# A change to a kernel

A Trainium2 kernel in raw Bass for eight cores. Each change is traced through the code before it is run; then its result is given, and at the end why.

## The inputs

From the reference program:

~~~python
kernel_name = 'mk_seq_postln_d1_jaxref_2048_0b6d9c'
~~~

The reference program's inputs, by name, type and shape, before any split over the cores:

~~~text
L0_attn_x: float32 [4, 2048, 2048]
L0_attn_w_q: float32 [2048, 2048]
L0_attn_w_k: float32 [2048, 2048]
L0_attn_w_v: float32 [2048, 2048]
L0_attn_w_o: float32 [2048, 2048]
L0_attn_gate: float32 [1]
L0_attn_memories: float32 [4, 2048, 2048]
L0_attn_memory_norms: float32 [4, 2048]
L0_ffn_w_up: float32 [4096, 2048]
L0_ffn_w_down: float32 [2048, 4096]
~~~

## The kernel

This version passes the check below. Parts that the changes do not touch are left out, as marked.

~~~python
import math
import numpy as np
import ml_dtypes
from contextlib import ExitStack
import concourse.bass as bass
import concourse.mybir as mybir
from concourse.bass_utils import run_bass_kernel_spmd
F32 = mybir.dt.float32
BF16 = mybir.dt.bfloat16
F8 = mybir.dt.float8e4
ALU = mybir.AluOpType
AX = mybir.AxisListType
AF = mybir.ActivationFunctionType
BF = ml_dtypes.bfloat16
D = 2048
S = 2048
M4 = 4
DI = 4096
NCK = 16
NCI = 32
OWN = 1024
CH = 512
ATT_SCALE = float(128) ** -0.5
LN_EPS = 1e-5
MAGIC = 12582912.0
ATT_EPS = 1e-6
Q_EPS = 1e-5
NB8 = 8
QUNITS = ([(oc, 0) for oc in range(4)] + [(oc, 1) for oc in range(4)]
          + [(oc, lc) for oc in range(4, NCK) for lc in (0, 1)]
          + [(oc, lc) for oc in range(NCK) for lc in (2, 3)])
NQ = len(QUNITS)
NPAIR = 8
NSTEP = 16 * NPAIR
MAG_Q, MAG_KV = 32, 20
def cell_order():
    cells = [("k", 0, n) for n in range(8)] + [("v", 0, n) for n in range(16)]
    for step in range(NSTEP + 2):
        p, t = divmod(step, 16)
        if p < NPAIR - 1:
            cells += [("k", p + 1, t)] if t < 8 else [("v", p + 1, 2 * t - 16), ("v", p + 1, 2 * t - 15)]
        if step % 2 and step >= 3:
            cells.append(("o", (step - 3) // 2, 0))
    return {c: i for i, c in enumerate(cells)}
CELL = cell_order()
NA = 40
def build_program():
    nc = bass.Bass("TRN2", target_bir_lowering=False)
    dt = nc.dram_tensor
# ... lines 50 to 67 left out
    wdn8 = dt("wdn8", [4 * 128, NCI * CH], F8, kind="Internal")
# ... lines 69 to 71 left out
    with root:
        def sem(name):
            return root.enter_context(nc.semaphore(name))
        base = (int(nc.sbuf_base) + 31) // 32 * 32
        def tile(name, parts, cols, dtype, at):
            return nc.alloc_sbuf_tensor_at(name, [parts, cols], dtype, offset=base + at)
        idb = tile("idb", 128, 128, BF16, 212544)
        onerf = tile("onerf", 1, 128, F32, 212000)
        onecf = tile("onecf", 128, 1, F32, 211968)
        gb = tile("gb", 128, 2, F32, 211680)
        wtilb = tile("wtilb", 128, M4, F32, 211648)
        coefb = tile("coefb", 128, 8 * M4, F32, 211520)
        rr = tile("rr", 1, 16, F32, 211456)
        swupb = tile("swupb", 128, 1, F32, 211424)
        swdnb = tile("swdnb", 128, 1, F32, 211392)
        thrup = tile("thrup", 128, 1, F32, 211360)
        thrdn = tile("thrdn", 128, 1, F32, 211328)
        swpart = tile("swpart", 128, 128, F32, 210816)
        swr = tile("swr", 1, 8, F32, 210464)
        mntf = tile("mntf", 128, NCK * M4, F32, 210176)
# ... lines 92 to 112 left out
        pt = [tile("pt0", 128, 16 * 256, BF16, 81920), tile("pt1", 128, 16 * 256, BF16, 90112)]
        pp = [tile("pp%d" % i, 128, S, BF16, 163840 + 4096 * i) for i in range(3)]
        sigT = tile("sigT", 128, NCK * OWN, BF16, 131072)
        scrB1 = tile("scrB1", 128, 2048, F32, 163840)
        scrB2 = tile("scrB2", 128, 2048, F32, 172032)
        membuf = [tile("membuf0", 128, M4 * NCK * 256, BF16, 0),
                  tile("membuf1", 128, M4 * NCK * 256, BF16, 32768)]
        mtok = [tile("mtok0", 128, 8 * 256, BF16, 65536), tile("mtok1", 128, 8 * 256, BF16, 69632)]
        wstA = [tile("wstA0", 128, 2048, F32, 180224), tile("wstA1", 128, 2048, F32, 188416)]
        tnbA = tile("tnbA", 128, 2048, BF16, 196608)
        toutA = [tile("toutA0", 128, 2048, F8, 200704), tile("toutA1", 128, 2048, F8, 202752)]
        wstB = [tile("wstB0", 128, 1024, F32, 114688), tile("wstB1", 128, 1024, F32, 118784)]
        tnbB = tile("tnbB", 128, 1024, BF16, 122880)
        toutB = [tile("toutB0", 128, 1024, F8, 124928), tile("toutB1", 128, 1024, F8, 125952)]
        wos = [tile("wos%d" % i, 128, NCK * CH, BF16, 16384 * i) for i in range(4)]
        yb = [tile("yb0", 128, D, F32, 180224), tile("yb1", 128, D, F32, 188416)]
        mag = tile("mag", 128, D, F32, 196608)
# ... lines 130 to 133 left out
        wdn = [tile("wdn%d" % u, 128, NCI * CH, F8, at) for u, at in enumerate((65536, 81920, 114688, 98304))]
# ... lines 135 to 138 left out
        rqT = [tile("rqT%d" % ss, 128, DI, BF16, 8192 * ss) for ss in range(8)]
        yd = [tile("yd%d" % i, 128, D, F32, 131072 + 8192 * i) for i in range(4)]
        magc = tile("magc", 128, 1, F32, 208896)
        swupb = tile("swupb", 128, 1, F32, 208928)
        swdnb = tile("swdnb", 128, 1, F32, 208960)
        thrup = tile("thrup", 128, 1, F32, 208992)
        thrdn = tile("thrdn", 128, 1, F32, 209024)
        st1 = tile("st1", 128, 48, F32, 209056)
        mv1 = tile("mv1", 128, 16, F32, 209248)
        mv2 = tile("mv2", 128, 16, F32, 209312)
        pm = tile("pm", 128, 16, F32, 209376)
        c8 = [tile("c8_%d" % i, 128, 8, F32, 209440 + 32 * i) for i in range(17)]
        (ve1, sd1, rs1, nb1, mx1, qs1, f1, rm2, hm2, ih2, s2c, hh2, f2, ve2, sd2, rs2, nb2) = c8
        ps_all = root.enter_context(nc.psum_tensor("ps_all", [128, 4096], F32))
        ps = [ps_all[:, i * 512:(i + 1) * 512] for i in range(8)]
        psb_all = ps_all.bitcast(BF16)
        psb = [psb_all[:, i * 1024:(i + 1) * 1024] for i in range(8)]
        v_own, s_own = sem("v_own"), sem("s_own")
        owned = {"v": 0, "s": 0}
        def vset(ins):
            owned["v"] += 1
            ins.then_inc(v_own, 1)
            nc.vector.wait_ge(v_own, owned["v"])
        def sset(ins):
            owned["s"] += 1
            ins.then_inc(s_own, 1)
            nc.scalar.wait_ge(s_own, owned["s"])
# ... lines 166 to 175 left out
        s_mm, mx_v, p_s, n_v, tb_mm, pt_ev = (
            sem(n) for n in ("s_mm", "mx_v", "p_s", "n_v", "tb_mm", "pt_ev"))
        ac_mm, ac_ev = sem("ac_mm"), sem("ac_ev")
        g_sig, g_mm, g_v, sw_red = (sem(n) for n in ("g_sig", "g_mm", "g_v", "sw_red"))
        sg_all = sem("sg_all")
        rel_mm, rel_v, rel_exp, wt_v, wt_mm = (sem(n) for n in ("rel_mm", "rel_v", "rel_exp", "wt_v", "wt_mm"))
        rawt_mm, coef_v = sem("rawt_mm"), sem("coef_v")
        m_mm, m_s, m_v = (sem(n) for n in ("m_mm", "m_s", "m_v"))
        swred_v, swsum_mm, swsc_v, swbc_mm, sw_v = (
            sem(n) for n in ("swred_v", "swsum_mm", "swsc_v", "swbc_mm", "sw_v"))
        t_mm, t_ev = sem("t_mm"), sem("t_ev")
        wa_in, wa_st = [sem("wa_in0"), sem("wa_in1")], [sem("wa_st0"), sem("wa_st1")]
        wb_in, wb_st = [sem("wb_in0"), sem("wb_in1")], [sem("wb_st0"), sem("wb_st1")]
        ta_v, tb_v = sem("ta_v"), sem("tb_v")
        wo_in = [sem("wo_in%d" % i) for i in range(4)]
        wu_in = [sem("wu_in%d" % i) for i in range(8)]
        wd_in = [sem("wd_in%d" % i) for i in range(4)]
# ... lines 193 to 195 left out
        cell_mm, cell_ev = sem("cell_mm"), sem("cell_ev")
# ... lines 197 to 201 left out
        WO, UP, DN = 0, 32, 96
        def bank_of(c):
            return 2 + c % 6
        NB = 2 * (64 - NA)
        def piece(i):
            if i < 32:
                j, c = divmod(i, 4)
                return wup8, wupB, j, c * 2048
            u, c = divmod(i - 32, 8)
            return wdn8, wdnB, u, c * 2048
        def pieces_a(n):
            return max(0, min(NA, NA * (n - 2) // 54))
        def pieces_b(n):
            return min(NB, NB * n // 58)
        areas, last_in, before = [], {0: -1, 1: -1}, []
        for step in range(NSTEP):
            j = step % 8
# ... lines 219 to 223 left out
        def scores(step):
            n = 128 * (step % 8 + 1)
            if len(areas[step]) == 2:
                return ps_all[:, 0:2048].rearrange("p (w c) -> p w c", w=2)[:, :, 0:n]
            a = areas[step][0] * 1024
            return ps_all[:, a:a + 1024].rearrange("p (w c) -> p w c", w=2)[:, :, 0:n]
        pieces_of, piece_end = [], []
        for step in range(NSTEP):
# ... lines 232 to 236 left out
        def pool_program(g):
            def chunk(lc):
                for dq in range(4):
                    g.dma_start(xTb[:, lc * 8192 + dq * 2048: lc * 8192 + (dq + 1) * 2048],
                                xB.ap()[lc * 128:(lc + 1) * 128, dq * 2048:(dq + 1) * 2048]
                                ).then_inc(x_in[lc] if lc else x0_in[dq], 16)
            def query_weights(oc):
                g.dma_start(wq[oc][:], wqB.ap()[oc * 128:(oc + 1) * 128, :]).then_inc(wq_in[oc], 16)
# ... lines 245 to 281 left out
            for ht in range(4):
# ... lines 283 to 285 left out
                                woB.ap()[ht * 128:(ht + 1) * 128, dq * 2048:(dq + 1) * 2048]
                                ).then_inc(wo_in[ht], 16)
                if ht == 1:
                    g.wait_ge(ta_v, NA)
                    for b in range(2):
                        g.dma_start(yb[b][:], x_own.ap()[b * 128:(b + 1) * 128, :]).then_inc(xr_in[b], 16)
            g.wait_ge(wa_st[0], 16 * (NA // 2))
            g.wait_ge(wa_st[1], 16 * (NA // 2))
            for j in range(6):
                if j == 4:
                    g.wait_ge(m_v, 64)
                g.dma_start(wup[j][:], wup8.ap()[j * 128:(j + 1) * 128, :]).then_inc(wu_in[j], 16)
            def keep(b):
                g.wait_ge(x2_s, b + 1)
                g.dma_start(x2d.ap()[b * 128:(b + 1) * 128, :], yb[b % 2][:]).then_inc(x2_st[b % 2], 16)
# ... lines 301 to 307 left out
            for j in (6, 7):
                g.dma_start(wup[j][:], wup8.ap()[j * 128:(j + 1) * 128, :]).then_inc(wu_in[j], 16)
            keep(7)
            g.wait_ge(cell_mm, UP + 32)
            g.dma_start(wdn[0][:], wdn8.ap()[0:128, :]).then_inc(wd_in[0], 16)
            g.wait_ge(wb_st[0], 16 * (48 - NA))
            g.wait_ge(wb_st[1], 16 * (48 - NA))
            g.wait_ge(cell_mm, UP + 48)
            g.dma_start(wdn[1][:, 0:8192], wdn8.ap()[128:256, 0:8192]).then_inc(wd_in[1], 16)
            g.wait_ge(tb_v, NB)
            g.wait_ge(wb_st[0], 16 * (NB // 2))
            g.wait_ge(wb_st[1], 16 * (NB // 2))
            g.dma_start(wdn[2][:], wdn8.ap()[256:384, :]).then_inc(wd_in[2], 16)
            g.wait_ge(cell_mm, DN)
            g.dma_start(wdn[1][:, 8192:16384], wdn8.ap()[128:256, 8192:16384]).then_inc(wd_in[1], 16)
            g.wait_ge(x2_st[0], 64)
            g.wait_ge(x2_st[1], 64)
            g.dma_start(yd[0][:], x2d.ap()[0:128, :]).then_inc(x2_in[0], 16)
            g.dma_start(wdn[3][:], wdn8.ap()[384:512, :]).then_inc(wd_in[3], 16)
            for ss in range(1, 8):
# ... lines 328 to 330 left out
        def sync_program(sy):
# ... lines 332 to 340 left out
            for i in range(128):
# ... lines 342 to 347 left out
                else:
                    rb, chb = divmod(i - 64, 16)
                    part = wdnB.ap()[rb * 128:(rb + 1) * 128, chb * 1024:(chb + 1) * 1024]
                sy.dma_start(swst[buf][:], part).then_inc(sw_in[buf], 16)
            sy.wait_ge(n_v, NSTEP)
            sy.wait_ge(sw_red, 128)
            def fetch_a(i):
                kept, given, row, col = piece(i)
                sy.dma_start(wstA[i % 2][:], given.ap()[row * 128:(row + 1) * 128, col:col + 2048]
                             ).then_inc(wa_in[i % 2], 16)
            fetch_a(0)
            fetch_a(1)
            for i in range(NA):
                kept, given, row, col = piece(i)
                sy.wait_ge(ta_v, i + 1)
                sy.dma_start(kept.ap()[row * 128:(row + 1) * 128, col:col + 2048], toutA[i % 2][:]
                             ).then_inc(wa_st[i % 2], 16)
                if i + 2 < NA:
                    fetch_a(i + 2)
            def fetch_b(i):
                kept, given, row, col = piece(NA + i // 2)
                c0 = col + 1024 * (i % 2)
                sy.dma_start(wstB[i % 2][:], given.ap()[row * 128:(row + 1) * 128, c0:c0 + 1024]
                             ).then_inc(wb_in[i % 2], 16)
            sy.wait_ge(cell_mm, UP)
            fetch_b(0)
            fetch_b(1)
            for i in range(NB):
                kept, given, row, col = piece(NA + i // 2)
                c0 = col + 1024 * (i % 2)
                sy.wait_ge(tb_v, i + 1)
                sy.dma_start(kept.ap()[row * 128:(row + 1) * 128, c0:c0 + 1024], toutB[i % 2][:]
                             ).then_inc(wb_st[i % 2], 16)
                if i + 2 < NB:
                    fetch_b(i + 2)
            for ss in range(8):
                sy.wait_ge(ob_s, ss + 1)
                sy.dma_start(out.ap()[ss * 128:(ss + 1) * 128, :], yd[ss % 4][:]).then_inc(out_st[ss % 4], 16)
            for i in range(4):
                sy.wait_ge(out_st[i], 32)
        def tensor_program(t):
            t.wait_ge(mn_in, 16)
            def raw(n):
                oc, lc = QUNITS[n]
                t.wait_ge(q_ev, n + 1)
                t.matmul(ps[6 + lc][0:M4, 0:CH], mntb[:, oc * M4:(oc + 1) * M4], sig[n % 3][:],
                         start=(oc == 0), stop=(oc == NCK - 1)).then_inc(raw_mm, 1)
# ... lines 395 to 409 left out
            def free_cell(cell):
                i = CELL[cell]
                if i >= 2:
                    t.wait_ge(ac_ev, i - 1)
                return ps[4 + i % 2]
            def keys(p, n):
                hip, st = divmod(n, 4)
                t.wait_ge(k_in, 16 * (p + 1))
                dst = free_cell(("k", p, n))
                for dc in range(NCK):
                    mm = t.matmul(dst[:, 0:CH], kw[:, dc * 256 + hip * 128: dc * 256 + hip * 128 + 128],
                                  xTb[:, st * 8192 + dc * CH: st * 8192 + (dc + 1) * CH],
                                  start=(dc == 0), stop=(dc == NCK - 1))
                mm.then_inc(ac_mm, 1)
            def values(p, kb):
                t.wait_ge(v_in, 16 * (p + 1))
                dst = free_cell(("v", p, kb))
                c0 = (kb // 4) * 8192 + (kb % 4) * 128
                for dc in range(NCK):
                    mm = t.matmul(dst[:, 0:256], xTb[:, c0 + dc * CH: c0 + dc * CH + 128],
                                  vw[:, dc * 256:(dc + 1) * 256], start=(dc == 0), stop=(dc == NCK - 1))
                mm.then_inc(ac_mm, 1)
# ... lines 432 to 473 left out
            def weights_turned(step):
                n = 128 * (step % 8 + 1)
                t.wait_ge(n_v, step + 1)
                for b, s0, s1 in pieces_of[step]:
                    if b >= 2:
                        t.wait_ge(pt_ev, b - 1)
                    for s_ in range(s0, s1):
                        c0 = (s_ % 2) * n + (s_ // 2) * 128
                        mm = t.transpose(psb[6 + b % 2][:, (s_ - s0) * 128:(s_ - s0 + 1) * 128],
                                         pp[step % 3][:, c0:c0 + 128], idb[:])
                    mm.then_inc(tb_mm, 1)
            def outputs(i):
                h, two = divmod(i, 4)
                p = h // 2
                step = 2 * i + 1
                t.wait_ge(pt_ev, piece_end[step])
                dst = free_cell(("o", i, 0))
                blocks = 4 * two + 4
                for s_ in range(blocks):
                    kb = (s_ % 2) * 8 + s_ // 2
                    c0 = 0 if s_ < blocks - 2 else 128
                    mm = t.matmul(dst[:, c0:256], vv[p % 2][:, kb * 256 + (h % 2) * 128: kb * 256 + (h % 2) * 128 + 128],
                                  pt[i % 2][:, s_ * 256 + c0:(s_ + 1) * 256],
                                  start=(s_ == 0), stop=(s_ == blocks - 1))
                mm.then_inc(ac_mm, 1)
# ... lines 499 to 509 left out
                    weights_turned(step - 1)
                if step % 2 and step >= 3:
                    outputs((step - 3) // 2)
            t.wait_ge(pt_ev, piece_end[-1])
            t.wait_ge(swred_v, 1)
            t.matmul(ps[6][0:1, 0:1], pm[:, 0:1], onecf[:, 0:1], start=True, stop=True)
            t.matmul(ps[6][0:1, 1:2], pm[:, 1:2], onecf[:, 0:1], start=True, stop=True).then_inc(swsum_mm, 1)
            t.wait_ge(sig_in, 256)
            t.wait_ge(p_s, NSTEP)
            def turned(oc):
                t.wait_ge(m_v, 8 * (oc // 2 + 1))
                if oc == 0:
                    t.wait_ge(ac_ev, len(CELL))
                if oc >= 2:
                    t.wait_ge(t_ev, oc - 1)
                for ss in range(8):
                    c0 = ss * 256 + (oc % 2) * 128
                    mm = t.transpose(psb[4 + oc % 2][:, ss * 128:(ss + 1) * 128],
                                     mtok[(oc // 2) % 2][:, c0:c0 + 128], idb[:])
                mm.then_inc(t_mm, 1)
            for et in range(8):
                buf = et % 2
                t.wait_ge(mem_in[buf], 64 * (et // 2 + 1))
                for ss in range(8):
# ... lines 534 to 541 left out
                                          membuf[buf][:, (m * NCK + dc) * 256:(m * NCK + dc + 1) * 256],
                                          start=(dc == 0), stop=(dc == NCK - 1))
                    mm.then_inc(m_mm, 1)
                    if n == 1:
                        t.wait_ge(swsc_v, 1)
                        t.matmul(ps[7][:, 0:4], onerf[:, :], swr[0:1, 2:6], start=True, stop=True
                                 ).then_inc(swbc_mm, 1)
                    if et and ss in (2, 5):
                        turned(2 * et - 2 + (ss == 5))
            turned(14)
            turned(15)
            t.wait_ge(t_ev, 16)
            def cell_bank(c):
                if c >= 6:
                    t.wait_ge(cell_ev, c - 5)
                return ps[bank_of(c)]
            def x_turned(ss):
                t.wait_ge(xq_v, ss + 1)
                for h2 in range(2):
                    i = 2 * ss + h2
                    if i >= 2:
                        t.wait_ge(tr_ev, i - 1)
                    for j in range(8):
                        dc = h2 * 8 + j
                        mm = t.transpose(psb[i % 2][:, j * 128:(j + 1) * 128],
                                         xq[:, dc * 128:(dc + 1) * 128], idb[:])
                    mm.then_inc(tr_mm, 1)
# ... lines 569 to 581 left out
            def r_turned(ss, k):
                n = 4 * ss + k
                t.wait_ge(rq_v, n + 1)
                t.wait_ge(tr_ev, 16 + n - 1)
                for j in range(8):
                    mm = t.transpose(psb[n % 2][:, j * 128:(j + 1) * 128],
                                     rq[n % 2][:, j * 128:(j + 1) * 128], idb[:])
                mm.then_inc(tr_mm, 1)
# ... lines 590 to 620 left out
        def scalar_program(s):
# ... lines 622 to 630 left out
            def taken(cell):
                kind, p, n = cell
                i = CELL[cell]
                bank = ps[4 + i % 2]
                if kind == "k":
                    hip, st = divmod(n, 4)
                    dst, given = kT[p % 2][:, hip * S + st * CH: hip * S + (st + 1) * CH], bank[:, 0:CH]
                elif kind == "v":
                    dst, given = vv[p % 2][:, n * 256:(n + 1) * 256], bank[:, 0:256]
                else:
                    h, two = divmod(p, 4)
                    dst, given = lsT[:, h * OWN + two * 256: h * OWN + (two + 1) * 256], bank[:, 0:256]
                s.wait_ge(ac_mm, i + 1)
                s.activation(dst, given, AF.Copy).then_inc(ac_ev, 1)
            def weights_taken(step):
                i, half = divmod(step, 2)
                for b, s0, s1 in pieces_of[step]:
                    s.wait_ge(tb_mm, b + 1)
                    if i >= 2:
                        s.wait_ge(ac_mm, CELL["o", i - 2, 0] + 1)
                    dst = pt[i % 2][:, s0 * 256:s1 * 256].rearrange("p (c w) -> p c w", w=256)
                    s.activation(dst[:, :, half * 128:(half + 1) * 128],
                                 psb[6 + b % 2][:, 0:(s1 - s0) * 128].rearrange("p (c w) -> p c w", w=128), AF.Copy
                                 ).then_inc(pt_ev, 1)
            def rel_weights():
                s.wait_ge(rel_v, 1)
                s.activation(rr[0:1, 9:13], rr[0:1, 5:9], AF.Exp).then_inc(rel_exp, 1)
# ... lines 658 to 663 left out
            for step in range(NSTEP + 3):
# ... lines 665 to 667 left out
                    weights_taken(step - 2)
                if step % 2 == 0 and step >= 4:
                    taken(("o", (step - 4) // 2, 0))
                if more and u >= 8:
                    taken(("v", p + 1, 2 * u - 16))
                if step < NSTEP:
                    n = 128 * (step % 8 + 1)
# ... lines 675 to 695 left out
            def x_taken(ss):
                for h2 in range(2):
                    i = 2 * ss + h2
                    s.wait_ge(tr_mm, i + 1)
                    s.activation(xqT[:, ss * D + h2 * 1024: ss * D + (h2 + 1) * 1024],
                                 psb[i % 2][:, 0:1024], AF.Copy).then_inc(tr_ev, 1)
            s.wait_ge(wa_st[0], 16 * (NA // 2))
            s.wait_ge(wa_st[1], 16 * (NA // 2))
            for b in range(8):
                y = yb[b % 2][:]
                s.wait_ge(l1a_v, b + 1)
# ... lines 707 to 716 left out
            def r_taken(ss, k):
                n = 4 * ss + k
                s.wait_ge(tr_mm, 16 + n + 1)
                s.activation(rqT[ss][:, k * 1024:(k + 1) * 1024], psb[n % 2][:, 0:1024], AF.Copy
                             ).then_inc(tr_ev, 1)
# ... lines 722 to 739 left out
        def vector_program(v):
            def magnitude(i):
                buf = i % 4
                v.wait_ge(sw_in[buf], 16 * (i // 4 + 1))
                v.reduce_sum(swpart[:, i:i + 1], swst[buf][:], AX.X, apply_absolute_value=True
                             ).then_inc(sw_red, 1)
# ... lines 746 to 792 left out
            def divided(step):
                c = step % 4
                n = 128 * (step % 8 + 1)
                v.wait_ge(p_s, step + 1)
                vset(v.reciprocal(rden[:, c:c + 1], den[:, c:c + 1]))
                v.tensor_scalar(pp[step % 3][:, 0:2 * n], pp[step % 3][:, 0:2 * n], rden[:, c:c + 1], gb[:, 1:2],
                                ALU.mult, ALU.mult).then_inc(n_v, 1)
            for step in range(NSTEP):
                c = step % 4
                v.wait_ge(s_mm, step + 1)
                v.tensor_reduce(nmax[:, c:c + 1], scores(step), AX.XY, ALU.max, negate=True).then_inc(mx_v, 1)
                if step:
                    divided(step - 1)
                if mags < 128:
                    magnitude(mags)
                    mags += 1
            divided(NSTEP - 1)
            v.memset(magc[:], MAGIC)
            v.wait_ge(sw_red, 128)
            vset(v.reduce_sum(pm[:, 0:1], swpart[:, 0:64], AX.X))
            v.reduce_sum(pm[:, 1:2], swpart[:, 64:128], AX.X).then_inc(swred_v, 1)
            def gated(oc):
                cols = slice(oc * OWN, (oc + 1) * OWN)
                v.wait_ge(t_mm, oc + 1)
                v.scalar_tensor_tensor(lsT[:, cols], psb[4 + oc % 2][:, 0:1024], gb[:, 0:1], lsT[:, cols],
                                       ALU.mult, ALU.add).then_inc(t_ev, 1)
            def thresholds():
                v.wait_ge(swsum_mm, 1)
                vset(v.tensor_copy(swr[0:1, 0:2], ps[6][0:1, 0:2]))
                vset(v.tensor_scalar(swr[0:1, 2:4], swr[0:1, 0:2], 1.0 / (D * DI), Q_EPS, ALU.mult, ALU.max))
                v.tensor_single_scalar(swr[0:1, 4:6], swr[0:1, 2:4], 0.5, ALU.mult).then_inc(swsc_v, 1)
                v.wait_ge(swbc_mm, 1)
                for dst, j in ((swupb, 0), (swdnb, 1), (thrup, 2)):
                    v.tensor_copy(dst[:], ps[7][:, j:j + 1])
                v.tensor_copy(thrdn[:], ps[7][:, 3:4]).then_inc(sw_v, 1)
                v.wait_ge(sw_v, 1)
            def ternary_a(i):
                thr = thrup if i < 32 else thrdn
                v.wait_ge(wa_in[i % 2], 16 * (i // 2 + 1))
                if i:
                    v.wait_ge(ta_v, i)
                vset(v.tensor_scalar(tnbA[:], wstA[i % 2][:], -1.0, thr[:, 0:1], ALU.mult, ALU.is_gt))
                if i >= 2:
                    v.wait_ge(wa_st[i % 2], 16 * (i // 2))
                v.scalar_tensor_tensor(toutA[i % 2][:], wstA[i % 2][:], thr[:, 0:1], tnbA[:],
                                       ALU.is_gt, ALU.subtract, saturate=False).then_inc(ta_v, 1)
            def ternary_b(i):
                v.wait_ge(wb_in[i % 2], 16 * (i // 2 + 1))
                if i:
                    v.wait_ge(tb_v, i)
                vset(v.tensor_scalar(tnbB[:], wstB[i % 2][:], -1.0, thrdn[:, 0:1], ALU.mult, ALU.is_gt))
                if i >= 2:
                    v.wait_ge(wb_st[i % 2], 16 * (i // 2))
                v.scalar_tensor_tensor(toutB[i % 2][:], wstB[i % 2][:], thrdn[:, 0:1], tnbB[:],
                                       ALU.is_gt, ALU.subtract, saturate=False).then_inc(tb_v, 1)
            for n in range(64):
                et, ss = divmod(n, 8)
                grp, off = 2 * (ss % 2), 512 * (n % 2)
                if n == 1:
                    thresholds()
                v.wait_ge(m_s, n + 1)
                v.scalar_tensor_tensor(scrB2[:, off:off + 256], ps[grp][:, 256:512],
                                       coefb[:, ss * M4 + 1:ss * M4 + 2], scrB1[:, off:off + 256],
# ... lines 856 to 861 left out
                v.tensor_add(mtok[et % 2][:, ss * 256:(ss + 1) * 256],
                             scrB2[:, off:off + 256], scrB2[:, off + 256:off + 512]).then_inc(m_v, 1)
                if et and ss in (3, 6):
                    gated(2 * et - 2 + (ss == 6))
                for i in range(pieces_a(n), pieces_a(n + 1)):
                    ternary_a(i)
            gated(14)
            gated(15)
            def wo_cell(ss, ht):
                c = WO + 4 * ss + ht
                y = yb[ss % 2][:, ht * CH:(ht + 1) * CH]
                if ht == 0:
                    v.wait_ge(xr_in[ss % 2], 16 * (ss // 2 + 1))
                v.wait_ge(cell_mm, c + 1)
                v.tensor_tensor(y, ps[bank_of(c)], y, ALU.add).then_inc(cell_ev, 1)
                v.wait_ge(cell_ev, c + 1)
                s0 = (ss % 2) * 24 + ht * 6
                vset(v.bn_stats(st1[:, s0:s0 + 6], y))
            def ln1_moments(b):
                vset(v.bn_aggr(mv1[:, 2 * b:2 * b + 2], st1[:, (b % 2) * 24:(b % 2) * 24 + 24]))
                v.tensor_single_scalar(ve1[:, b:b + 1], mv1[:, 2 * b + 1:2 * b + 2], LN_EPS, ALU.add
                                       ).then_inc(l1a_v, 1)
            def ln1_scale(b):
                v.wait_ge(l1_s, b + 1)
                vset(v.reciprocal(rs1[:, b:b + 1], sd1[:, b:b + 1]))
                v.tensor_scalar(nb1[:, b:b + 1], mv1[:, 2 * b:2 * b + 1], -1.0, rs1[:, b:b + 1],
                                ALU.mult, ALU.mult).then_inc(l1b_v, 1)
            def x_scale(b):
                v.wait_ge(x2_s, b + 1)
                vset(v.reduce_max(mx1[:, b:b + 1], yb[b % 2][:], AX.X, apply_absolute_value=True))
                vset(v.tensor_single_scalar(mx1[:, b:b + 1], mx1[:, b:b + 1], Q_EPS, ALU.max))
                vset(v.reciprocal(qs1[:, b:b + 1], mx1[:, b:b + 1]))
                v.tensor_single_scalar(qs1[:, b:b + 1], qs1[:, b:b + 1], 127.0, ALU.mult).then_inc(l1c_v, 1)
                vset(v.tensor_scalar(f1[:, b:b + 1], mx1[:, b:b + 1], 1.0 / 127.0, swupb[:, 0:1],
                                     ALU.mult, ALU.mult))
            def x_whole(b):
                v.wait_ge(mag_s, b + 1)
                if b:
                    v.wait_ge(tr_mm, 2 * b)
                v.tensor_single_scalar(xq[:], mag[:], MAGIC, ALU.subtract).then_inc(xq_v, 1)
            def ln1_step(b, ht):
                if ht == 0:
                    ln1_scale(b)
                elif ht == 1:
                    x_scale(b)
                elif ht == 3:
                    x_whole(b)
# ... lines 909 to 914 left out
            def up_cell(ss, j):
                c = UP + 8 * ss + j
                if j == 0 and ss >= 1:
                    v.wait_ge(sq_s, 4 * ss - 4)
                    v.wait_ge(x2_st[0], 64)
                    v.wait_ge(x2_st[1], 64)
                v.wait_ge(cell_mm, c + 1)
                v.tensor_scalar(rbuf[ss][:, j * CH:(j + 1) * CH], ps[bank_of(c)], 0.0, None, ALU.max, ALU.max,
                                accum_out=pm[:, (ss % 2) * 8 + j:(ss % 2) * 8 + j + 1]).then_inc(cell_ev, 1)
            def r_scale(ss):
                one = slice(ss, ss + 1)
                v.wait_ge(cell_ev, UP + 8 * ss + 8)
                vset(v.reduce_max(rm2[:, one], pm[:, (ss % 2) * 8:(ss % 2) * 8 + 8], AX.X))
                vset(v.tensor_scalar(hm2[:, one], rm2[:, one], f1[:, one], math.sqrt(Q_EPS), ALU.mult, ALU.max))
                vset(v.reciprocal(ih2[:, one], hm2[:, one]))
                v.tensor_scalar(s2c[:, one], ih2[:, one], f1[:, one], math.sqrt(127.0), ALU.mult, ALU.mult
                                ).then_inc(s2_v, 1)
                vset(v.tensor_scalar(hh2[:, one], hm2[:, one], hm2[:, one], 1.0 / 127.0, ALU.mult, ALU.mult))
                vset(v.tensor_scalar(f2[:, one], hh2[:, one], swdnb[:, 0:1], None, ALU.mult))
            def r_whole(ss, k):
                n = 4 * ss + k
                v.wait_ge(sq_s, n + 1)
                v.wait_ge(tr_mm, 16 + max(0, n - 1))
                v.tensor_scalar(rq[n % 2][:], sq[n % 2][:], MAGIC, MAGIC, ALU.add, ALU.subtract).then_inc(rq_v, 1)
            for ss in range(8):
                for j in range(8):
                    up_cell(ss, j)
                    if ss == 0 and j < 4:
                        ln1_step(7, j)
                    if ss and 1 <= j <= 4:
                        r_whole(ss - 1, j - 1)
                    n = 8 * ss + j
                    for i in range(pieces_b(n), pieces_b(n + 1)):
                        ternary_b(i)
                r_scale(ss)
            def down_cell(ss, u):
                c = DN + 4 * ss + u
                y = yd[ss % 4][:, u * CH:(u + 1) * CH]
                if u == 0:
                    v.wait_ge(x2_in[ss % 4], 16 * (ss // 4 + 1))
                v.wait_ge(cell_mm, c + 1)
                v.scalar_tensor_tensor(y, ps[bank_of(c)], f2[:, ss:ss + 1], y, ALU.mult, ALU.add
                                       ).then_inc(cell_ev, 1)
                v.wait_ge(cell_ev, c + 1)
                s0 = (ss % 2) * 24 + u * 6
                vset(v.bn_stats(st1[:, s0:s0 + 6], y))
# ... lines 961 to 982 left out
def own_rows(h):
    return np.concatenate([np.arange(b * 128, (b + 1) * 128) for b in range(h, 16, 2)])
def _mask(h):
    p = np.arange(128)
    tri = np.where(p[None, :] <= p[:, None], 0.0, -1e9)
    other = np.full((128, 128), -1e9 if h == 0 else 0.0)
    return np.concatenate([tri, other], axis=1).astype(BF)
_CONSTS = None
def _consts():
    global _CONSTS
    if _CONSTS is None:
        _CONSTS = {
            "identb": np.eye(128, dtype=BF),
            "ident4": np.eye(4, dtype=np.float32),
            "onesrf": np.ones((1, 128), np.float32),
            "onescf": np.ones((128, 1), np.float32),
        }
    return _CONSTS
def _blocked(w, width):
    rows, cols = w.shape
    b = w.reshape(rows // 128, 128, cols // width, width).transpose(2, 1, 0, 3)
    return np.ascontiguousarray(b.reshape(cols // width * 128, rows // 128 * width))
# ... lines 1005 to 1023 left out
    for core in range(8):
# ... lines 1025 to 1033 left out
    for core in range(8):
# ... lines 1035 to 1037 left out
~~~

## The check

Each version is built for the chip and then run in the instruction-level simulator with its race detector on. The run must end, and the outputs must be finite and agree with the reference within bounds. A version can fail by a data race, a semaphore race, a deadlock, NaN or inf, wrong values, a read of memory that it has not written, or a refusal by the build. The simulator fills memory that was never written with NaN and refuses most reads of bytes that still belong to an earlier tile. The race detector takes semaphore waits and drains, with what follows from them, as order. Queue order serves between TensorE's matmuls and transposes, except in the row-tile case below; on another engine it does not order a compute instruction's write after an earlier compute instruction's read, whatever the distance. It also counts as data races, when nothing orders them, two engines on one PSUM bank and 32-partition quadrant, reads included; two matmuls from different row tiles of one tiling mode into one bank and quadrant; and two Pool instructions in which different Q7 cores both read or both write the same 16 partitions, the cores being counted from each operand's start partition. A wait on an engine's compute instruction covers its earlier compute instructions. Most reads of SBUF or PSUM bytes last written under another tensor's name are refused, padding included.

## Change 1, to the kernel above

~~~diff
--- before.py
+++ after.py
@@ -33,6 +33,7 @@
 NPAIR = 8
 NSTEP = 16 * NPAIR
 MAG_Q, MAG_KV = 32, 20
+SUM_STEP, THR_STEP, PIECE_STEP = 41, 43, 46
 def cell_order():
     cells = [("k", 0, n) for n in range(8)] + [("v", 0, n) for n in range(16)]
     for step in range(NSTEP + 2):
@@ -41,9 +42,11 @@
             cells += [("k", p + 1, t)] if t < 8 else [("v", p + 1, 2 * t - 16), ("v", p + 1, 2 * t - 15)]
         if step % 2 and step >= 3:
             cells.append(("o", (step - 3) // 2, 0))
+        if step in (SUM_STEP, THR_STEP):
+            cells.append(("w", step, 0))
     return {c: i for i, c in enumerate(cells)}
 CELL = cell_order()
-NA = 40
+NA, NP = 40, 64
 def build_program():
     nc = bass.Bass("TRN2", target_bir_lowering=False)
     dt = nc.dram_tensor
@@ -82,10 +85,6 @@
         wtilb = tile("wtilb", 128, M4, F32, 211648)
         coefb = tile("coefb", 128, 8 * M4, F32, 211520)
         rr = tile("rr", 1, 16, F32, 211456)
-        swupb = tile("swupb", 128, 1, F32, 211424)
-        swdnb = tile("swdnb", 128, 1, F32, 211392)
-        thrup = tile("thrup", 128, 1, F32, 211360)
-        thrdn = tile("thrdn", 128, 1, F32, 211328)
         swpart = tile("swpart", 128, 128, F32, 210816)
         swr = tile("swr", 1, 8, F32, 210464)
         mntf = tile("mntf", 128, NCK * M4, F32, 210176)
@@ -113,17 +112,14 @@
         pt = [tile("pt0", 128, 16 * 256, BF16, 81920), tile("pt1", 128, 16 * 256, BF16, 90112)]
         pp = [tile("pp%d" % i, 128, S, BF16, 163840 + 4096 * i) for i in range(3)]
         sigT = tile("sigT", 128, NCK * OWN, BF16, 131072)
-        scrB1 = tile("scrB1", 128, 2048, F32, 163840)
-        scrB2 = tile("scrB2", 128, 2048, F32, 172032)
+        scrB1 = tile("scrB1", 128, 1024, F32, 163840)
+        scrB2 = tile("scrB2", 128, 1024, F32, 172032)
         membuf = [tile("membuf0", 128, M4 * NCK * 256, BF16, 0),
                   tile("membuf1", 128, M4 * NCK * 256, BF16, 32768)]
         mtok = [tile("mtok0", 128, 8 * 256, BF16, 65536), tile("mtok1", 128, 8 * 256, BF16, 69632)]
-        wstA = [tile("wstA0", 128, 2048, F32, 180224), tile("wstA1", 128, 2048, F32, 188416)]
-        tnbA = tile("tnbA", 128, 2048, BF16, 196608)
-        toutA = [tile("toutA0", 128, 2048, F8, 200704), tile("toutA1", 128, 2048, F8, 202752)]
-        wstB = [tile("wstB0", 128, 1024, F32, 114688), tile("wstB1", 128, 1024, F32, 118784)]
-        tnbB = tile("tnbB", 128, 1024, BF16, 122880)
-        toutB = [tile("toutB0", 128, 1024, F8, 124928), tile("toutB1", 128, 1024, F8, 125952)]
+        wst = [tile("wst0", 128, 2048, F32, 188416), tile("wst1", 128, 2048, F32, 196608)]
+        tnb = tile("tnb", 128, 2048, BF16, 176128)
+        tout = [tile("tout0", 128, 2048, F8, 180224), tile("tout1", 128, 2048, F8, 182272)]
         wos = [tile("wos%d" % i, 128, NCK * CH, BF16, 16384 * i) for i in range(4)]
         yb = [tile("yb0", 128, D, F32, 180224), tile("yb1", 128, D, F32, 188416)]
         mag = tile("mag", 128, D, F32, 196608)
@@ -139,10 +135,8 @@
         rqT = [tile("rqT%d" % ss, 128, DI, BF16, 8192 * ss) for ss in range(8)]
         yd = [tile("yd%d" % i, 128, D, F32, 131072 + 8192 * i) for i in range(4)]
         magc = tile("magc", 128, 1, F32, 208896)
-        swupb = tile("swupb", 128, 1, F32, 208928)
-        swdnb = tile("swdnb", 128, 1, F32, 208960)
-        thrup = tile("thrup", 128, 1, F32, 208992)
-        thrdn = tile("thrdn", 128, 1, F32, 209024)
+        sw4 = tile("sw4", 128, 4, F32, 208928)
+        swupb, swdnb, thrup, thrdn = (sw4[:, i:i + 1] for i in range(4))
         st1 = tile("st1", 128, 48, F32, 209056)
         mv1 = tile("mv1", 128, 16, F32, 209248)
         mv2 = tile("mv2", 128, 16, F32, 209312)
@@ -181,12 +175,10 @@
         rel_mm, rel_v, rel_exp, wt_v, wt_mm = (sem(n) for n in ("rel_mm", "rel_v", "rel_exp", "wt_v", "wt_mm"))
         rawt_mm, coef_v = sem("rawt_mm"), sem("coef_v")
         m_mm, m_s, m_v = (sem(n) for n in ("m_mm", "m_s", "m_v"))
-        swred_v, swsum_mm, swsc_v, swbc_mm, sw_v = (
-            sem(n) for n in ("swred_v", "swsum_mm", "swsc_v", "swbc_mm", "sw_v"))
+        swred_v, swsc_v, sw_s = sem("swred_v"), sem("swsc_v"), sem("sw_s")
         t_mm, t_ev = sem("t_mm"), sem("t_ev")
-        wa_in, wa_st = [sem("wa_in0"), sem("wa_in1")], [sem("wa_st0"), sem("wa_st1")]
-        wb_in, wb_st = [sem("wb_in0"), sem("wb_in1")], [sem("wb_st0"), sem("wb_st1")]
-        ta_v, tb_v = sem("ta_v"), sem("tb_v")
+        wt_in, wt_st = [sem("wt_in0"), sem("wt_in1")], [sem("wt_st0"), sem("wt_st1")]
+        th_v = sem("th_v")
         wo_in = [sem("wo_in%d" % i) for i in range(4)]
         wu_in = [sem("wu_in%d" % i) for i in range(8)]
         wd_in = [sem("wd_in%d" % i) for i in range(4)]
@@ -202,17 +194,14 @@
         WO, UP, DN = 0, 32, 96
         def bank_of(c):
             return 2 + c % 6
-        NB = 2 * (64 - NA)
         def piece(i):
             if i < 32:
                 j, c = divmod(i, 4)
                 return wup8, wupB, j, c * 2048
             u, c = divmod(i - 32, 8)
             return wdn8, wdnB, u, c * 2048
-        def pieces_a(n):
-            return max(0, min(NA, NA * (n - 2) // 54))
-        def pieces_b(n):
-            return min(NB, NB * n // 58)
+        def pieces_m(n):
+            return NA + max(0, min(NP - NA, (NP - NA) * (n - 2) // 50))
         areas, last_in, before = [], {0: -1, 1: -1}, []
         for step in range(NSTEP):
             j = step % 8
@@ -286,11 +275,11 @@
                                 woB.ap()[ht * 128:(ht + 1) * 128, dq * 2048:(dq + 1) * 2048]
                                 ).then_inc(wo_in[ht], 16)
                 if ht == 1:
-                    g.wait_ge(ta_v, NA)
+                    g.wait_ge(th_v, NP)
+                    g.wait_ge(wt_st[0], 16 * (NP // 2))
+                    g.wait_ge(wt_st[1], 16 * (NP // 2))
                     for b in range(2):
                         g.dma_start(yb[b][:], x_own.ap()[b * 128:(b + 1) * 128, :]).then_inc(xr_in[b], 16)
-            g.wait_ge(wa_st[0], 16 * (NA // 2))
-            g.wait_ge(wa_st[1], 16 * (NA // 2))
             for j in range(6):
                 if j == 4:
                     g.wait_ge(m_v, 64)
@@ -310,14 +299,9 @@
             keep(7)
             g.wait_ge(cell_mm, UP + 32)
             g.dma_start(wdn[0][:], wdn8.ap()[0:128, :]).then_inc(wd_in[0], 16)
-            g.wait_ge(wb_st[0], 16 * (48 - NA))
-            g.wait_ge(wb_st[1], 16 * (48 - NA))
+            g.dma_start(wdn[2][:], wdn8.ap()[256:384, :]).then_inc(wd_in[2], 16)
             g.wait_ge(cell_mm, UP + 48)
             g.dma_start(wdn[1][:, 0:8192], wdn8.ap()[128:256, 0:8192]).then_inc(wd_in[1], 16)
-            g.wait_ge(tb_v, NB)
-            g.wait_ge(wb_st[0], 16 * (NB // 2))
-            g.wait_ge(wb_st[1], 16 * (NB // 2))
-            g.dma_start(wdn[2][:], wdn8.ap()[256:384, :]).then_inc(wd_in[2], 16)
             g.wait_ge(cell_mm, DN)
             g.dma_start(wdn[1][:, 8192:16384], wdn8.ap()[128:256, 8192:16384]).then_inc(wd_in[1], 16)
             g.wait_ge(x2_st[0], 64)
@@ -349,37 +333,20 @@
                     rb, chb = divmod(i - 64, 16)
                     part = wdnB.ap()[rb * 128:(rb + 1) * 128, chb * 1024:(chb + 1) * 1024]
                 sy.dma_start(swst[buf][:], part).then_inc(sw_in[buf], 16)
-            sy.wait_ge(n_v, NSTEP)
             sy.wait_ge(sw_red, 128)
-            def fetch_a(i):
+            def fetch(i):
                 kept, given, row, col = piece(i)
-                sy.dma_start(wstA[i % 2][:], given.ap()[row * 128:(row + 1) * 128, col:col + 2048]
-                             ).then_inc(wa_in[i % 2], 16)
-            fetch_a(0)
-            fetch_a(1)
-            for i in range(NA):
+                sy.dma_start(wst[i % 2][:], given.ap()[row * 128:(row + 1) * 128, col:col + 2048]
+                             ).then_inc(wt_in[i % 2], 16)
+            fetch(0)
+            fetch(1)
+            for i in range(NP):
                 kept, given, row, col = piece(i)
-                sy.wait_ge(ta_v, i + 1)
-                sy.dma_start(kept.ap()[row * 128:(row + 1) * 128, col:col + 2048], toutA[i % 2][:]
-                             ).then_inc(wa_st[i % 2], 16)
-                if i + 2 < NA:
-                    fetch_a(i + 2)
-            def fetch_b(i):
-                kept, given, row, col = piece(NA + i // 2)
-                c0 = col + 1024 * (i % 2)
-                sy.dma_start(wstB[i % 2][:], given.ap()[row * 128:(row + 1) * 128, c0:c0 + 1024]
-                             ).then_inc(wb_in[i % 2], 16)
-            sy.wait_ge(cell_mm, UP)
-            fetch_b(0)
-            fetch_b(1)
-            for i in range(NB):
-                kept, given, row, col = piece(NA + i // 2)
-                c0 = col + 1024 * (i % 2)
-                sy.wait_ge(tb_v, i + 1)
-                sy.dma_start(kept.ap()[row * 128:(row + 1) * 128, c0:c0 + 1024], toutB[i % 2][:]
-                             ).then_inc(wb_st[i % 2], 16)
-                if i + 2 < NB:
-                    fetch_b(i + 2)
+                sy.wait_ge(th_v, i + 1)
+                sy.dma_start(kept.ap()[row * 128:(row + 1) * 128, col:col + 2048], tout[i % 2][:]
+                             ).then_inc(wt_st[i % 2], 16)
+                if i + 2 < NP:
+                    fetch(i + 2)
             for ss in range(8):
                 sy.wait_ge(ob_s, ss + 1)
                 sy.dma_start(out.ap()[ss * 128:(ss + 1) * 128, :], yd[ss % 4][:]).then_inc(out_st[ss % 4], 16)
@@ -510,10 +477,15 @@
                     weights_turned(step - 1)
                 if step % 2 and step >= 3:
                     outputs((step - 3) // 2)
-            t.wait_ge(pt_ev, piece_end[-1])
-            t.wait_ge(swred_v, 1)
-            t.matmul(ps[6][0:1, 0:1], pm[:, 0:1], onecf[:, 0:1], start=True, stop=True)
-            t.matmul(ps[6][0:1, 1:2], pm[:, 1:2], onecf[:, 0:1], start=True, stop=True).then_inc(swsum_mm, 1)
+                if step == SUM_STEP:
+                    t.wait_ge(swred_v, 1)
+                    dst = free_cell(("w", step, 0))
+                    t.matmul(dst[0:1, 0:1], pm[:, 0:1], onecf[:, 0:1], start=True, stop=True)
+                    t.matmul(dst[0:1, 1:2], pm[:, 1:2], onecf[:, 0:1], start=True, stop=True).then_inc(ac_mm, 1)
+                if step == THR_STEP:
+                    t.wait_ge(swsc_v, 1)
+                    dst = free_cell(("w", step, 0))
+                    t.matmul(dst[:, 0:4], onerf[:, :], swr[0:1, 2:6], start=True, stop=True).then_inc(ac_mm, 1)
             t.wait_ge(sig_in, 256)
             t.wait_ge(p_s, NSTEP)
             def turned(oc):
@@ -542,10 +514,6 @@
                                           membuf[buf][:, (m * NCK + dc) * 256:(m * NCK + dc + 1) * 256],
                                           start=(dc == 0), stop=(dc == NCK - 1))
                     mm.then_inc(m_mm, 1)
-                    if n == 1:
-                        t.wait_ge(swsc_v, 1)
-                        t.matmul(ps[7][:, 0:4], onerf[:, :], swr[0:1, 2:6], start=True, stop=True
-                                 ).then_inc(swbc_mm, 1)
                     if et and ss in (2, 5):
                         turned(2 * et - 2 + (ss == 5))
             turned(14)
@@ -637,9 +605,11 @@
                     dst, given = kT[p % 2][:, hip * S + st * CH: hip * S + (st + 1) * CH], bank[:, 0:CH]
                 elif kind == "v":
                     dst, given = vv[p % 2][:, n * 256:(n + 1) * 256], bank[:, 0:256]
-                else:
+                elif kind == "o":
                     h, two = divmod(p, 4)
                     dst, given = lsT[:, h * OWN + two * 256: h * OWN + (two + 1) * 256], bank[:, 0:256]
+                if kind == "w":
+                    dst, given = (swr[0:1, 0:2], bank[0:1, 0:2]) if p == SUM_STEP else (sw4[:, 0:4], bank[:, 0:4])
                 s.wait_ge(ac_mm, i + 1)
                 s.activation(dst, given, AF.Copy).then_inc(ac_ev, 1)
             def weights_taken(step):
@@ -668,6 +638,9 @@
                     weights_taken(step - 2)
                 if step % 2 == 0 and step >= 4:
                     taken(("o", (step - 4) // 2, 0))
+                if step - 1 in (SUM_STEP, THR_STEP):
+                    taken(("w", step - 1, 0))
+                    s.nop().then_inc(sw_s, 1)
                 if more and u >= 8:
                     taken(("v", p + 1, 2 * u - 16))
                 if step < NSTEP:
@@ -699,8 +672,7 @@
                     s.wait_ge(tr_mm, i + 1)
                     s.activation(xqT[:, ss * D + h2 * 1024: ss * D + (h2 + 1) * 1024],
                                  psb[i % 2][:, 0:1024], AF.Copy).then_inc(tr_ev, 1)
-            s.wait_ge(wa_st[0], 16 * (NA // 2))
-            s.wait_ge(wa_st[1], 16 * (NA // 2))
+            s.wait_ge(th_v, NP)
             for b in range(8):
                 y = yb[b % 2][:]
                 s.wait_ge(l1a_v, b + 1)
@@ -797,59 +769,60 @@
                 vset(v.reciprocal(rden[:, c:c + 1], den[:, c:c + 1]))
                 v.tensor_scalar(pp[step % 3][:, 0:2 * n], pp[step % 3][:, 0:2 * n], rden[:, c:c + 1], gb[:, 1:2],
                                 ALU.mult, ALU.mult).then_inc(n_v, 1)
+            def mean_parts():
+                v.wait_ge(sw_red, 128)
+                vset(v.reduce_sum(pm[:, 0:1], swpart[:, 0:64], AX.X))
+                v.reduce_sum(pm[:, 1:2], swpart[:, 64:128], AX.X).then_inc(swred_v, 1)
+            def thresholds():
+                v.wait_ge(sw_s, 1)
+                vset(v.tensor_scalar(swr[0:1, 2:4], swr[0:1, 0:2], 1.0 / (D * DI), Q_EPS, ALU.mult, ALU.max))
+                v.tensor_single_scalar(swr[0:1, 4:6], swr[0:1, 2:4], 0.5, ALU.mult).then_inc(swsc_v, 1)
+            def ternary_half(n):
+                i, second = divmod(n, 2)
+                thr = thrup if i < 32 else thrdn
+                if not second:
+                    v.wait_ge(wt_in[i % 2], 16 * (i // 2 + 1))
+                    if i:
+                        v.wait_ge(th_v, i)
+                    vset(v.tensor_scalar(tnb[:], wst[i % 2][:], -1.0, thr, ALU.mult, ALU.is_gt))
+                else:
+                    if i >= 2:
+                        v.wait_ge(wt_st[i % 2], 16 * (i // 2))
+                    v.scalar_tensor_tensor(tout[i % 2][:], wst[i % 2][:], thr, tnb[:],
+                                           ALU.is_gt, ALU.subtract, saturate=False).then_inc(th_v, 1)
+            halves = 0
             for step in range(NSTEP):
                 c = step % 4
                 v.wait_ge(s_mm, step + 1)
                 v.tensor_reduce(nmax[:, c:c + 1], scores(step), AX.XY, ALU.max, negate=True).then_inc(mx_v, 1)
                 if step:
                     divided(step - 1)
-                if mags < 128:
+                for _ in range(min(2, 128 - mags)):
                     magnitude(mags)
                     mags += 1
+                if step == SUM_STEP - 1:
+                    mean_parts()
+                if step == SUM_STEP + 1:
+                    thresholds()
+                if step == PIECE_STEP - 1:
+                    v.wait_ge(sw_s, 2)
+                if step >= PIECE_STEP and halves < 2 * NA:
+                    ternary_half(halves)
+                    halves += 1
             divided(NSTEP - 1)
+            while halves < 2 * NA:
+                ternary_half(halves)
+                halves += 1
             v.memset(magc[:], MAGIC)
-            v.wait_ge(sw_red, 128)
-            vset(v.reduce_sum(pm[:, 0:1], swpart[:, 0:64], AX.X))
-            v.reduce_sum(pm[:, 1:2], swpart[:, 64:128], AX.X).then_inc(swred_v, 1)
+            v.wait_ge(coef_v, 8)
             def gated(oc):
                 cols = slice(oc * OWN, (oc + 1) * OWN)
                 v.wait_ge(t_mm, oc + 1)
                 v.scalar_tensor_tensor(lsT[:, cols], psb[4 + oc % 2][:, 0:1024], gb[:, 0:1], lsT[:, cols],
                                        ALU.mult, ALU.add).then_inc(t_ev, 1)
-            def thresholds():
-                v.wait_ge(swsum_mm, 1)
-                vset(v.tensor_copy(swr[0:1, 0:2], ps[6][0:1, 0:2]))
-                vset(v.tensor_scalar(swr[0:1, 2:4], swr[0:1, 0:2], 1.0 / (D * DI), Q_EPS, ALU.mult, ALU.max))
-                v.tensor_single_scalar(swr[0:1, 4:6], swr[0:1, 2:4], 0.5, ALU.mult).then_inc(swsc_v, 1)
-                v.wait_ge(swbc_mm, 1)
-                for dst, j in ((swupb, 0), (swdnb, 1), (thrup, 2)):
-                    v.tensor_copy(dst[:], ps[7][:, j:j + 1])
-                v.tensor_copy(thrdn[:], ps[7][:, 3:4]).then_inc(sw_v, 1)
-                v.wait_ge(sw_v, 1)
-            def ternary_a(i):
-                thr = thrup if i < 32 else thrdn
-                v.wait_ge(wa_in[i % 2], 16 * (i // 2 + 1))
-                if i:
-                    v.wait_ge(ta_v, i)
-                vset(v.tensor_scalar(tnbA[:], wstA[i % 2][:], -1.0, thr[:, 0:1], ALU.mult, ALU.is_gt))
-                if i >= 2:
-                    v.wait_ge(wa_st[i % 2], 16 * (i // 2))
-                v.scalar_tensor_tensor(toutA[i % 2][:], wstA[i % 2][:], thr[:, 0:1], tnbA[:],
-                                       ALU.is_gt, ALU.subtract, saturate=False).then_inc(ta_v, 1)
-            def ternary_b(i):
-                v.wait_ge(wb_in[i % 2], 16 * (i // 2 + 1))
-                if i:
-                    v.wait_ge(tb_v, i)
-                vset(v.tensor_scalar(tnbB[:], wstB[i % 2][:], -1.0, thrdn[:, 0:1], ALU.mult, ALU.is_gt))
-                if i >= 2:
-                    v.wait_ge(wb_st[i % 2], 16 * (i // 2))
-                v.scalar_tensor_tensor(toutB[i % 2][:], wstB[i % 2][:], thrdn[:, 0:1], tnbB[:],
-                                       ALU.is_gt, ALU.subtract, saturate=False).then_inc(tb_v, 1)
             for n in range(64):
                 et, ss = divmod(n, 8)
                 grp, off = 2 * (ss % 2), 512 * (n % 2)
-                if n == 1:
-                    thresholds()
                 v.wait_ge(m_s, n + 1)
                 v.scalar_tensor_tensor(scrB2[:, off:off + 256], ps[grp][:, 256:512],
                                        coefb[:, ss * M4 + 1:ss * M4 + 2], scrB1[:, off:off + 256],
@@ -863,8 +836,9 @@
                              scrB2[:, off:off + 256], scrB2[:, off + 256:off + 512]).then_inc(m_v, 1)
                 if et and ss in (3, 6):
                     gated(2 * et - 2 + (ss == 6))
-                for i in range(pieces_a(n), pieces_a(n + 1)):
-                    ternary_a(i)
+                for i in range(pieces_m(n), pieces_m(n + 1)):
+                    ternary_half(2 * i)
+                    ternary_half(2 * i + 1)
             gated(14)
             gated(15)
             def wo_cell(ss, ht):
@@ -892,7 +866,7 @@
                 vset(v.tensor_single_scalar(mx1[:, b:b + 1], mx1[:, b:b + 1], Q_EPS, ALU.max))
                 vset(v.reciprocal(qs1[:, b:b + 1], mx1[:, b:b + 1]))
                 v.tensor_single_scalar(qs1[:, b:b + 1], qs1[:, b:b + 1], 127.0, ALU.mult).then_inc(l1c_v, 1)
-                vset(v.tensor_scalar(f1[:, b:b + 1], mx1[:, b:b + 1], 1.0 / 127.0, swupb[:, 0:1],
+                vset(v.tensor_scalar(f1[:, b:b + 1], mx1[:, b:b + 1], 1.0 / 127.0, swupb,
                                      ALU.mult, ALU.mult))
             def x_whole(b):
                 v.wait_ge(mag_s, b + 1)
@@ -930,7 +904,7 @@
                 v.tensor_scalar(s2c[:, one], ih2[:, one], f1[:, one], math.sqrt(127.0), ALU.mult, ALU.mult
                                 ).then_inc(s2_v, 1)
                 vset(v.tensor_scalar(hh2[:, one], hm2[:, one], hm2[:, one], 1.0 / 127.0, ALU.mult, ALU.mult))
-                vset(v.tensor_scalar(f2[:, one], hh2[:, one], swdnb[:, 0:1], None, ALU.mult))
+                vset(v.tensor_scalar(f2[:, one], hh2[:, one], swdnb, None, ALU.mult))
             def r_whole(ss, k):
                 n = 4 * ss + k
                 v.wait_ge(sq_s, n + 1)
@@ -943,9 +917,6 @@
                         ln1_step(7, j)
                     if ss and 1 <= j <= 4:
                         r_whole(ss - 1, j - 1)
-                    n = 8 * ss + j
-                    for i in range(pieces_b(n), pieces_b(n + 1)):
-                        ternary_b(i)
                 r_scale(ss)
             def down_cell(ss, u):
                 c = DN + 4 * ss + u
~~~

### Trace

1. The hunks, in order.
- Constants `SUM_STEP, THR_STEP, PIECE_STEP = 41, 43, 46`; `cell_order` gains two "w" cells; `NP = 64`.
- Tiles: the four threshold tiles become columns of `sw4` (208928). `scrB1`/`scrB2` shrink to 1024 columns. `wst` is at 188416 and 196608, `tnb` at 176128, `tout` at 180224 and 182272. The A and B sets go.
- Semaphores: `sw_s`, `wt_in`, `wt_st` and `th_v` replace the older ones. `pieces_m` replaces `pieces_a`/`pieces_b`.
- Pool: the wait before `yb` becomes `th_v`, `wt_st`; `wdn[2]` loads after `UP + 32`.
- Sync: the `n_v` wait goes; one loop covers 64 pieces.
- Tensor: the sum and broadcast matmuls move into steps 41 and 43, on banks 4/5.
- Scalar: `taken` handles "w", followed by `s.nop().then_inc(sw_s, 1)`; the later wait becomes `th_v`.
- Vector: two magnitudes a step, `mean_parts` at 40, `thresholds` at 42, half pieces from 46, and `v.wait_ge(coef_v, 8)`.

2. Cell order. Does the scalar drain cells as the tensor fills them? At step 41, t is 9, so `cells` gets v 2, v 3, o 19, then w 41; step 42 adds v 4 and v 5. Scalar iteration 42 takes o `(42-4)//2` = 19, then w 41, then v `2*10-16` = 4. Step 43 gives v 6, v 7, o 20, w 43; iteration 44 takes o 20, w 43, v 8. The printed orders agree. `free_cell` waits `ac_ev >= i-1`, so bank `4 + i % 2` has been read before reuse.

3. Deadlock around the sums. `mean_parts` at vector step 40 needs 128 magnitudes. The starting value of `mags` is left out; if it is 32 + 20 = 52, the other 76 finish at two a step by step 37. The tensor waits `swred_v` in step 41, after `weights_turned(40)`, whose `n_v` 41 comes from vector step 41, later than `mean_parts`. `thresholds` at step 42 waits `sw_s` 1, due in scalar iteration 42, whose w 41 was issued by the tensor at step 41. The tensor's `swsc_v` wait in step 43 follows vector step 42. The `sw_s` 2 wait in vector step 45 needs w 43, taken in iteration 44. No printed cycle appears.

4. Weight pieces. `fetch(i+2)` is issued after `th_v >= i+1`, so wst's readers are finished. First half i waits `th_v >= i`, which frees `tnb`; its `vset` completes the write before the second half reads it. Second half i = 2 waits `wt_st[0] >= 16`, freeing `tout0`. Steps 46 to 125 run the 80 halves of pieces 0 to 39. `pieces_m(0)` is 40; a middle value, `pieces_m(27)`, is 40 + 24*25//50 = 52; `pieces_m(52)` is 64. Thus n = 51 finishes the last piece, and `wt_st` ends at 16*32 on each buffer, as the Pool waits expect.

5. Space reuse. `tnb` covers 176128 to 180224, directly after `scrB2` ends at 172032 + 4096. The largest scratch column in the printed lines is 512 + 512 = 1024, so the shrink fits. `yb0` (180224) covers both `tout` tiles and `yb1` covers `wst0`; Pool waits `th_v` 64 and both `wt_st` totals before loading them. `mag` covers `wst1`, and `s.wait_ge(th_v, NP)` lies ahead of the block loop. The attention-time owners of 176128 to 204800, and the owners of the `wdn[2]` tail at `UP + 32`, are in omitted lines. Nothing is concluded from them.

6. Removed tensor waits. `t.wait_ge(pt_ev, piece_end[-1])` is gone. Does a reader of banks 6 and 7 lose its guard? `outputs(63)` runs at step 129 and waits `piece_end[127]`, the same value. Before "turned" reuses banks 4 and 5 there remains `t.wait_ge(ac_ev, len(CELL))`. That question closes.

7. Operands. The matmul outputs `dst[0:1, 0:1]`, `dst[0:1, 1:2]` and `dst[:, 0:4]` are fp32 in one bank. The second `start=True` clears bits, not data, by the Trainium skill's PSUM page, and nothing accumulates there. The activation copies PSUM to fp32 SBUF. Columns 0 to 3 of `sw4` receive `swr[0:1, 2:6]`: scale up, scale down, threshold up, threshold down. The names map in that order. The increments of `coef_v` are left out, so the count 8 cannot be checked.

8. The hand-off scalar to vector. The write is `s.activation(dst, given, AF.Copy).then_inc(ac_ev, 1)` with dst `swr[0:1, 0:2]`. The signal the vector waits on comes from a different instruction: `s.nop().then_inc(sw_s, 1)`. The reader is `v.wait_ge(sw_s, 1)`, then `v.tensor_scalar(swr[0:1, 2:4], swr[0:1, 0:2], ...)`. Does the nop's increment imply that the copy has landed? The PSUM page of the Trainium skill says no: a nop is executed on the sequencer, which waits only for prior instructions to be dispatched, so a semaphore increment on a trailing nop is no completion signal. No wait on `ac_ev` and no drain separates the activation from the nop.

9. Is there another order for that read? At vector step 42 the last scalar signal waited on is `p_s` 42, from `divided(41)`, for scores step 41. The printed scalar loop takes w 41 in iteration 42, so that signal does not follow the copy as far as the printed lines show. `swsc_v` comes after the read. The vector never waits on `ac_ev` here. The `swr` read therefore rests on the nop alone. The check's rule that a wait on an engine's instruction covers earlier ones would close it only if the nop counts as an instruction of the engine rather than of its sequencer.

10. The second hand-off. `sw4` is written in iteration 44 with its own nop, and vector step 45 waits `sw_s` 2. Its first reader is step 46, after `divided(45)` waits `p_s` 46, which is a later scalar signal. That read has a second guard even without the nop; only `swr` is exposed.

11. Weighing. The piece ring, the cell order and the bank reuse close on printed waits. The open fault is the read of `swr[0:1, 0:2]` at vector step 42 against the activation that writes it, ordered only by a sequencer nop. It is met before any piece is made ternary. The forecast is a data race on `swr`, with real doubt because the detector may let a nop cover the engine's earlier work.

Verdict before the run: it fails with a data race (chance of passing: 42 in 100).

### Result

The version failed with a data race.

~~~text
RaceCondition: Single-core race (core 0)
READ(swr_51) without proper synchronization with prior op WRITE(swr_51) which is Activation instruction #338, but this READ is only synchronized with Activation instructions through #335.
Prior Instruction I-17054 : ACT Activation out=[dt.float32@swr_51_set:[[8, 1], [1, 2]]] in=[dt.float32@ps_all_set+2048:[[4096, 1], [1, 2]], 0, 1, 0] func=ActivationFunctionType.Copy  update:S[ac_ev]++1
Current Instruction I-19455 : DVE TensorScalarPtr out=[dt.float32@swr_51_set+2:[[8, 1], [1, 2]]] in=[dt.float32@swr_51_set:[[8, 1], [1, 2]], 0.00000011920928955078125, 0.00001] op0=AluOpType.mult reverse0=False op1=AluOpType.max reverse1=False apply_transpose=False is_tensor_scalar_addr=False is_scalar_tensor_tensor=False is_tensor_tensor_scan=False negate_second_output=False  update:S[v_own]++1
~~~

## Trying a fix

Steps 8 and 9 found this: Activation #338 writes `swr[0:1, 0:2]`, while `thresholds` is ordered only through #335. The repair must wait on the copy's own `ac_ev` increment, at `CELL` index plus one. The `sw4` hand-off has the same slip and is mended likewise; both nops go.

~~~diff
--- before.py
+++ after.py
@@ -176,5 +176,5 @@
         rawt_mm, coef_v = sem("rawt_mm"), sem("coef_v")
         m_mm, m_s, m_v = (sem(n) for n in ("m_mm", "m_s", "m_v"))
-        swred_v, swsc_v, sw_s = sem("swred_v"), sem("swsc_v"), sem("sw_s")
+        swred_v, swsc_v = sem("swred_v"), sem("swsc_v")
         t_mm, t_ev = sem("t_mm"), sem("t_ev")
         wt_in, wt_st = [sem("wt_in0"), sem("wt_in1")], [sem("wt_st0"), sem("wt_st1")]
@@ -641,5 +641,4 @@
                 if step - 1 in (SUM_STEP, THR_STEP):
                     taken(("w", step - 1, 0))
-                    s.nop().then_inc(sw_s, 1)
                 if more and u >= 8:
                     taken(("v", p + 1, 2 * u - 16))
@@ -775,5 +774,5 @@
                 v.reduce_sum(pm[:, 1:2], swpart[:, 64:128], AX.X).then_inc(swred_v, 1)
             def thresholds():
-                v.wait_ge(sw_s, 1)
+                v.wait_ge(ac_ev, CELL["w", SUM_STEP, 0] + 1)
                 vset(v.tensor_scalar(swr[0:1, 2:4], swr[0:1, 0:2], 1.0 / (D * DI), Q_EPS, ALU.mult, ALU.max))
                 v.tensor_single_scalar(swr[0:1, 4:6], swr[0:1, 2:4], 0.5, ALU.mult).then_inc(swsc_v, 1)
@@ -806,5 +805,5 @@
                     thresholds()
                 if step == PIECE_STEP - 1:
-                    v.wait_ge(sw_s, 2)
+                    v.wait_ge(ac_ev, CELL["w", THR_STEP, 0] + 1)
                 if step >= PIECE_STEP and halves < 2 * NA:
                     ternary_half(halves)
~~~

Each cell's activation adds one to `ac_ev` in `CELL` order, so index plus one includes the copy itself. The copies stand in scalar iterations 42 and 44, ahead of what vector steps 42 and 45 need, so no new cycle appears. The remaining risk is a fault the first one hid: the early write of `sw4`, the ternary tiles during attention, the `coef_v` count of 8, or `wdn[2]` loaded at `UP + 32`, whose neighbours are left out. A pass is somewhat more likely than not. Chance of passing: 69 in 100.

The patched version passed the check.

The pass confirms that waiting on the copies' own `ac_ev` counts orders the `swr` read, and that none of the risks named in the forecast stops the check. It was not run on a chip. The patch cures the fault and gives up no part of the change. The "must" in the try is too strong: by the PSUM page of the Trainium skill, an increment on a drain after the copy would also be a completion signal. The `sw4` wait was not tested alone; step 10 gives that read a second guard through `p_s` 46, so the run does not show that it was needed.

## Why change 1 failed

The PSUM page of the Trainium skill gives the deciding rule: a nop runs on the sequencer, which waits only until earlier instructions are dispatched, so its increment is no completion signal. Before the change, VectorE filled `swr` with its own `tensor_copy` under `vset`, after `swsum_mm` from the matmul itself. By that page a chip could read `swr` before the copy lands, so the hazard is real there; not run.

The trace in hindsight. Step 8 decided it, and step 9 rightly ruled out `p_s` 42 as cover. The recounts hold: 80 halves run from step 46 to 125, and `pieces_m(27)` is 52. The doubt in steps 9 and 11, that the detector might let a nop cover earlier work, is settled: it does not. Step 3 rested on a possible start of 52 for `mags`, and steps 2, 5 and 7 touched left-out lines. The patched version's pass bears out the reading on deadlock and space reuse in the simulator only.

To carry over. When a change adds a semaphore increment on a nop after a compute instruction, check whether the reader is ordered, directly or through another engine's waits, after the producing instruction's own increment, after that of a later compute instruction of that engine, or after a drain that follows it; the nop alone does not order the data.
